# A change to a kernel

A Trainium2 kernel in raw Bass. Each change is traced through the code before it is run; then its result is given, and at the end why.

## The inputs

From the reference program:

~~~python
kernel_name = 'mk_gnn_preln_d4_gnn_r16_3ef119'
~~~

The reference program's inputs, by name, type and shape:

~~~text
x: float32 [6250, 128]
src: int32 [100000]
dst: int32 [100000]
edge_attr_32: float32 [100000, 32]
edge_attr_32_n2: float32 [100000, 32]
edge_attr_64: float32 [100000, 64]
edge_attr_64_n2: float32 [100000, 64]
edge_type_16: int32 [100000]
edge_weight: float32 [100000]
L0_gnn_eps: float32 [1]
L1_gnn_W_node: float32 [128, 128]
L1_gnn_b_node: float32 [128]
L1_gnn_conv_weight: float32 [3, 128, 128]
L1_gnn_w_ih: float32 [384, 128]
L1_gnn_w_hh: float32 [384, 128]
L1_gnn_b_ih: float32 [384]
L1_gnn_b_hh: float32 [384]
L2_gnn_weight: float32 [8, 128, 128]
L2_gnn_comp: float32 [16, 8]
L2_gnn_attn_w1: float32 [320, 128]
L2_gnn_attn_b1: float32 [128]
L2_gnn_attn_w2: float32 [128, 1]
L2_gnn_attn_b2: float32 [1]
L2_gnn_update: float32 [128, 128]
L3_gnn_W: float32 [128, 128]
L3_gnn_b: float32 [128]
~~~

## The kernel

This version passes the check below. Parts that the changes do not touch are left out, as marked.

~~~python
from contextlib import ExitStack, nullcontext
import concourse.bass as bass
from concourse import mybir
ALU = mybir.AluOpType
ACT = mybir.ActivationFunctionType
AX = mybir.AxisListType
F32 = mybir.dt.float32
BF16 = mybir.dt.bfloat16
I32 = mybir.dt.int32
U32 = mybir.dt.uint32
P = 128
D = 128
N = 6250
E = 100000
GN = 4
NG = -(-N // (P * GN))
NT = NG * GN
NP = NT * P
BLK = -(-N // P)
PAD_NODE = BLK * P - 1
R, B = 16, 8
LAYERS = 3
DE, DA = 64, 32
NN_FULL = N // P
N_REST = N - NN_FULL * P
BANK = 512
LN_EPS = 1e-5
TB = 112
NB = 7
# ... lines 30 to 33 left out
S = ET + BLK - 1
RD = 32
# ... lines 36 to 42 left out
EW_P, EW_C = 125, 16
EW_N = E // EW_P
EW_CHUNKS = EW_N // EW_C
PB = 8
PLACES = ET // PB
QB = 16
CH = 4
KC = P // CH
HB = BLK + 1
# ... lines 52 to 66 left out
XT, XC = 3 * GN, 4
LN0, N0, G0, G1, G2, N2, N3 = range(7)
# ... lines 69 to 72 left out
def gnn_kernel(nc, a, out):
# ... lines 74 to 76 left out
    with ExitStack() as ctx:
        def sb(name, shape, dt=F32):
            return ctx.enter_context(nc.sbuf_tensor(name, shape, dt))
        def sem(name):
            return ctx.enter_context(nc.semaphore(name))
# ... lines 82 to 90 left out
        ps = ctx.enter_context(nc.psum_tensor("ps", [P, 8, BANK], F32))
# ... lines 92 to 98 left out
        before = sb("before", [P, P])
# ... lines 100 to 109 left out
        X = sb("X", [P, NT, D])
        HNA = sb("HNA", [P, NT, W1])
        HN = HNA[:, :, 0:D]
        HTA = sb("HTA", [P, NT * W1])
        HT = HTA[:, 0:NP]
        acc3 = HTA[:, :].rearrange("p (t c) -> p t c", c=W1)
        HG = sb("HG", [P, GN, D])
# ... lines 117 to 122 stand in the diff
        nmean = sb("nmean", [P, NT])
        rstd = sb("rstd", [P, NT])
        nbias = sb("nbias", [P, NT])
        mhalf = sb("mhalf", [P, GN])
        inv_s = sb("inv_s", [P, NT])
        big = sb("big", [P, R * D])
        G = sb("G", [P, RD, W1])
        M = sb("M", [P, MR, P])
# ... lines 131 to 141 left out
        cmp = gate[:, :].bitcast(BF16).rearrange("p (b s) -> p b s", s=SW)
        T = HTA[:, 0:SC * 3 * P].rearrange("p (c x) -> p c x", c=SC)
        T_i = T.bitcast(I32)
        T_w = gate[:, 0:SC * P].rearrange("p (c x) -> p c x", c=SC)
        E_w = gate[:, BANK:BANK + SC * P].rearrange("p (c x) -> p c x", c=SC)
# ... lines 147 to 154 left out
        hs_row = gate[0:TB, 0:NB * P].rearrange("p (b c) -> p b c", b=NB)
        hs_i = hs_row.bitcast(I32)
        hs_eq = gate[0:TB, NB * P:NB * P + NB * P // 2].bitcast(BF16).rearrange("p (b c) -> p b c", b=NB)
# ... lines 158 to 173 left out
        chunks = sb("chunks", [P, NB, P])
        sorting = sb("sorting", [P, QB * BLK * 2 + PB * BLK + PB * BLK * 2])
        Qb = sorting[:, 0:2 * QB * BLK].rearrange("p (q c) -> p q c", q=2)
        pq = sorting[:, 2 * QB * BLK:(2 * QB + 2 * PB) * BLK].rearrange("p (q c) -> p q c", q=2)
        oh = sorting[:, (2 * QB + 2 * PB) * BLK:(2 * QB + 3 * PB) * BLK].bitcast(BF16) \
            .rearrange("p (q c) -> p q c", q=2)
        pos_f = sb("pos_f", [P, PB])
        wide = big[0:BLK, 0:2 * NB * P].rearrange("s (k b c) -> s k b c", k=2, b=NB)
        all_w = big[0:BLK, 2 * NB * P:2 * NB * P + P]
        pre_w = gate[0:BLK, 3 * BANK:3 * BANK + NB * P].rearrange("s (b c) -> s b c", b=NB)
        hi_f = gate[:, 0:ET]
        lo_i = gate[:, ET:2 * ET].bitcast(I32)
        lo_f = hs_t[:, 0:ET]
        hi_m = sorting[:, 0:2 * B4 * P].rearrange("p (q k c) -> p q k c", q=2, k=B4)
        lo_m = sorting[:, 2 * B4 * P:4 * B4 * P].rearrange("p (q k c) -> p q k c", q=2, k=B4)
        above = gate[:, ET:ET + KC * HB].rearrange("p (k h) -> p k h", k=KC)
        cix_f = sb("cix_f", [P, KC])
        rel3 = hs_t
        ix_d = ix_src
        b3_i = w_l[:, :].bitcast(I32)
        key3 = sb("key3", [T3_TB, T3_NB])
        under = gate[0:T3_TB, 0:T3_NB * (BLK - 1)].rearrange("p (t h) -> p t h", t=T3_NB)
        t_buf = [g_flat[:, q * R * D:(q + 1) * R * D] for q in range(2)]
        w_node = sb("w_node", [P, D])
        b_node = sb("b_node", [P, 1])
# ... lines 199 to 208 left out
        bb3 = gate[:, 0:S3]
        of_b3 = gate[0:BLK, S3:2 * S3]
        own3 = gate[:, S3:2 * S3]
        end3 = gate[:, 2 * S3:3 * S3]
        pk3 = gate[:, 2 * S3:3 * S3].bitcast(I32)
        low3 = gate[:, 3 * S3:4 * S3].bitcast(I32)
        low3_f = gate[:, 2 * S3:3 * S3]
# ... lines 216 to 223 left out
        w3T = sb("w3T", [P, D])
        b3 = sb("b3", [P, D])
# ... lines 226 to 236 left out
        by_rel = sorting[:, 0:RD * R].rearrange("p (s r) -> p s r", r=R)
# ... lines 238 to 282 left out
        s_g = [sem(f"s_g{u}") for u in range(RD)]
        s_mm = sem("s_mm")
        s_add = sem("s_add")
        s_hold = [sem(f"s_hold{k}") for k in range(3)]
        s_var = sem("s_var")
        s_rs = sem("s_rs")
# ... lines 289 to 294 stand in the diff
        s_a4 = sem("s_a4")
        s_a5 = sem("s_a5")
        s_a6 = sem("s_a6")
        s_a7 = sem("s_a7")
        s_a8 = sem("s_a8")
        s_a9 = sem("s_a9")
        s_a10 = sem("s_a10")
# ... lines 302 to 306 left out
        per = {
            "ln": (1, 1, 0, 0, 1, 1, 0),
            "a1": (0, 1, 1, 1, 1, 0, 1),
            "a3": (0, 1, 3, 3, 3, 1, 1),
            "a4": (0, 1, 3, 3, 3, 0, 0),
            "a5": (0, 1, 1, 1, 1, 0, 0),
            "a6": (0, 1, 1, 1, 0, 0, 1),
            "a7": (0, 0, 0, 0, 1, 1, 0),
            "a8": (0, 0, 2, 2, 2, 0, 1),
# ... lines 316 to 322 stand in the diff
        def stores(phase):
            return b("hst", phase)
        def unrolled(stages):
            deep = max(lag for lag, _ in stages)
            for s in range(NG + deep):
                for lag, step in stages:
                    if 0 <= s - lag < NG:
                        step(s - lag)
        def rounds(eng, r0, r1):
            return nullcontext(r0) if r1 == r0 + 1 else eng.Fori(r0, r1)
        def group(t, g):
# ... lines 334 to 339 stand in the diff
            for c in range(c0, c1):
                t = i * GN + c // 4
                if t < BLK:
                    yield t, c % 4
        PARTS = ((0, 4), (4, 10), (10, 16))
        N_LOADS = 26
        block = ctx.enter_context(nc.Block())
        rows_of = h_rows.rearrange("(t p) d -> p t d", p=P)
        @block.sync
        def _(sp):
            for s in (s_hst, *s_ts):
                sp.sem_inc(s, 16)
            sp.wait_ge(s_pad, 1)
            for k in range(XC - 1):
                at = slice(k * XT, (k + 1) * XT)
                sp.dma_start(X[:, at, :], a["x"][k * XT * P:(k + 1) * XT * P].rearrange("(t p) d -> p t d", p=P)) \
                    .then_inc(s_x[k], 16)
            at = (XC - 1) * XT
            sp.dma_start(X[:, at:NN_FULL, :], a["x"][at * P:NN_FULL * P].rearrange("(t p) d -> p t d", p=P)) \
                .then_inc(s_x[XC - 1], 16)
            sp.dma_start(X[0:N_REST, NN_FULL, :], a["x"][NN_FULL * P:N]).then_inc(s_x[XC - 1], 16)
            def load(dst, src):
                sp.dma_start(dst, src).then_inc(s_w, 16)
# ... lines 363 to 365 left out
            load(w_node[:], a["L1_gnn_W_node"])
            load(b_node[:], a["L1_gnn_b_node"].rearrange("(p c) -> p c", c=1))
# ... lines 368 to 377 left out
            load(b3[:], row(a["L3_gnn_b"], P))
# ... lines 379 to 387 left out
            sp.dma_start(ew_flat[E:EP].rearrange("(p c) -> p c", p=11), zf[0:11, 0:32]).then_inc(s_ews, 16)
            sp.dma_start(by_src[0:ASIDE].rearrange("c k -> (c k)").rearrange("(p k c) -> p k c", p=P, c=T3_TB),
                         zf[:, 0:T3_TB].rearrange("p (k c) -> p k c", k=1).broadcast_to((P, T3_NB, T3_TB))) \
                .then_inc(s_zd, 16)
            with sp.Fori(0, NG) as i:
                sp.wait_ge(s_hg, b("ln", LN0) + i + 1)
                sp.dma_start(rows_of[:, bass.ds(i * GN, GN), :], group(HN, i)).then_inc(s_hst, 16)
            sp.wait_ge(s_tabc, 16 * 12)
            sp.wait_ge(s_list, 1)
            for k in range(2):
                sp.dma_start(rows_i[:, k], tab_i[:, k * P:(k + 1) * P].rearrange("(b p) c -> p b c", p=TB)) \
# ... lines 399 to 401 left out
            def ew_load(c, q):
                at = bass.ds(c * EW_C, EW_C)
                sp.dma_start(za[:, q, 0, :, :], z_dram[:, at, :]).then_inc(s_ewl[q], 16)
                sp.dma_start(za[:, q, 1, :, :], e_dram[:, at, :]).then_inc(s_ewl[q], 16)
            for q in range(2):
                ew_load(q, q)
            with sp.Fori(0, EW_CHUNKS // 2 - 1) as i:
                for q in range(2):
                    sp.wait_ge(s_ewc, 2 * i + q + 1)
                    ew_load(2 * i + 2 + q, q)
            sp.wait_ge(s_ewc, EW_CHUNKS)
            sp.dma_start(ew_flat[0:E].rearrange("(p c) -> p c", p=EW_P), ew_t).then_inc(s_ews, 16)
            def h_store(phase, src, ready, at):
# ... lines 415 to 421 stand in the diff
            q_of = q_flat.rearrange("(j c) -> j c", c=QB * BLK)
            def q_load(j, q):
                sp.dma_start(Qb[:, q, :], q_of[bass.ds(j, 1), :].broadcast_to((P, QB * BLK))) \
                    .then_inc(s_qld[q], 16)
            for q in range(2):
                q_load(q, q)
            for j in range(2, ET // QB):
                sp.wait_ge(s_pl, (j - 1) * (QB // PB))
                q_load(j, j % 2)
            for l in range(LAYERS - 1):
                h_store(G0 + l, lambda i: HS[:], s_a6, b("a6", G0 + l))
            t_out = t_rows.rearrange("(t p r) d -> p t (r d)", p=P, r=R)
            def table_out(h):
                def step(i):
                    for t in range(i * GN + 2 * h, min(BLK, i * GN + 2 * h + 2)):
                        for e in range(2):
                            sp.wait_ge(s_te[e], 1 + 2 * (t + 1))
                        sp.dma_start(t_out[:, t, :], t_buf[t % 2]).then_inc(s_ts[t % 2], 16)
                return step
            def rows_out(i):
                sp.wait_ge(s_hg, b("ln", G2) + i + 1)
                sp.dma_start(rows_of[:, i * GN:(i + 1) * GN, :], HG[:]).then_inc(s_hst, 16)
# ... lines 444 to 455 stand in the diff
                pool.sem_inc(s, 1)
            nc.gpsimd.iota(irow[:], [[1, P]], base=0, channel_multiplier=0,
                           allow_small_or_imprecise_dtypes=True)
            nc.gpsimd.iota(icol[:], [[0, 1]], base=0, channel_multiplier=1,
                           allow_small_or_imprecise_dtypes=True)
            nc.gpsimd.iota(tcol[:], [[TB, NB]], base=0, channel_multiplier=1,
# ... lines 462 to 472 left out
            def gather(to, table, ix):
                return nc.gpsimd.indirect_dma_start(to, None, table, bass.IndirectOffsetOnAxis(ap=ix, axis=0))
# ... lines 475 to 479 left out
            def deviation(phase, i):
                at = slice(i * GN, (i + 1) * GN)
                pool.wait_ge(s_var, b("ln", phase) + i + 1)
                nc.gpsimd.tensor_tensor(rstd[:, at], var_e[:, at], mhalf[:], ALU.pow).then_inc(s_rs, 1)
                pool.wait_ge(s_rs, b("ln", phase) + i + 1)
                nc.gpsimd.tensor_tensor(nbias[:, at], nmean[:, at], rstd[:, at], ALU.mult).then_inc(s_ln, 1)
            placed = [0]
            def scatter(n):
                for c in range(placed[0], min(CHUNKS, placed[0] + n)):
                    v, k = divmod(c, KC)
                    nc.gpsimd.indirect_dma_start(
                        by_src, bass.IndirectOffsetOnAxis(ap=cix[:, c:c + 1], axis=0),
# ... lines 492 to 495 left out
            for i in range(NG):
# ... lines 497 to 501 left out
            pool.wait_ge(s_hst, 16 * stores(N0))
            gather_pass(PASS_L0, 0, S, h_rows, ix_src)
            pool.wait_ge(s_ews, 32)
            pool.wait_ge(s_cnt, 1)
            for i in range(NG):
                deviation(N0, i)
                if i < SC:
# ... lines 509 to 515 stand in the diff
                    pool.wait_ge(s_zd, 16)
                    pool.wait_ge(s_cix, done)
                    pool.wait_ge(s_part, 2 + done)
                for i in range(NG):
                    if per["ln"][ph]:
                        deviation(ph, i)
                    scatter(SCT[ph])
            pool.wait_ge(s_hst, 16 * b("hst", N2))
# ... lines 524 to 537 left out
            for i in range(NG):
                deviation(N2, i)
            pool.wait_ge(s_list, 2)
            pool.wait_ge(s_hst, 16 * stores(N3))
            gather_pass(PASS_L3, 0, S3, h_rows, ix_d)
        @block.tensor
        def _(pe):
# ... lines 545 to 548 left out
            def mm(dst, lhsT, rhs, start=True, stop=True):
                return nc.tensor.matmul(dst, lhsT, rhs, start=start, stop=stop, skip_group_check=True)
            def one_round(k, r, n, extra=None, steps=RD):
                for u in range(steps):
# ... lines 553 to 559 left out
                    mm(ps[:, u % SLOTS, 0:n], M[:, u % MR, :], G[:, u, 0:n]).then_inc(s_mm, 1)
# ... lines 561 to 567 left out
            def staircase(k0, k1, tb, nb, steps):
                unit()
                for c in range(SC):
                    for t in range(nb):
                        mm(ps[:, k1, c:c + 1], cmp[0:tb, t, c * P:(c + 1) * P], ones_b[0:tb, 0:1],
                           start=t == 0, stop=t == nb - 1)
                for t in range(nb):
                    mm(two[:, k0, 0:BANK], ones_b[0:tb, :], cmp[0:tb, t, 0:BANK], start=t == 0, stop=t == nb - 1)
                    last = mm(two[:, k0, BANK:steps], ones_b[0:tb, :], cmp[0:tb, t, BANK:steps],
                              start=t == 0, stop=t == nb - 1)
                last.then_inc(s_tr, 1)
            def by_step(k, of):
                for c in range(SC):
                    last = nc.tensor.transpose(two[:, k, c * P:(c + 1) * P], of(c), ident[:])
                return last
            def by_edge(k, tiles):
                unit()
                for t in range(NB):
                    at = t * TB if t < 4 else BANK + (t - 4) * TB
                    last = nc.tensor.transpose(two[:, k, at:at + TB], tiles[:, t, :], ident[0:TB, 0:TB])
                last.then_inc(s_tr, 1)
            def turn(dst, src, done):
                for j in range(GN):
                    last = nc.tensor.transpose(ps[:, dst, j * P:(j + 1) * P], src(j), ident[:])
                last.then_inc(done, 1)
            def new_h(j):
                return dS[:, j * P:(j + 1) * P]
            for s in (s_a1, s_a3, s_a5, s_a9, s_pm):
# ... lines 596 to 598 left out
            for k in range(3):
                last = by_step(k, lambda c: T[:, c, k * P:(k + 1) * P])
# ... lines 601 to 609 left out
            nc.tensor.transpose(ps[:, 7, 0:D], l3_raw, ident[:]).then_inc(s_tr, 1)
            unit()
            for l in range(LAYERS):
                last = mm(ps[:, 4 + l, 0:3 * D], convT[:, l, :], ihT)
            last.then_inc(s_tr, 1)
            gather_pass(PASS_L0, SORT_AT, NRD, D)
# ... lines 616 to 631 stand in the diff
                last = mm(ps[0:BLK, 6, v:v + 1], cnt[:, 0:BLK, v], ones[0:TB, 0:1])
            last.then_inc(s_tr, 1)
            unit()
            for v in range(NB):
                to = ps[0:TB, 7, v * BLK:(v + 1) * BLK]
                mm(to, before[0:TB, 0:TB], cnt[:, 0:BLK, v], stop=False)
                mm(to, wide[:, 0, v, 0:TB], before4[:, 0:BLK], start=False)
            for v in range(NB):
                mm(ps[:, 6, v * HB:(v + 1) * HB], wide[:, 0, v, :], before[0:BLK, 0:HB])
                to = ps[:, 5, v * HB:(v + 1) * HB]
                mm(to, wide[:, 1, v, :], before[0:BLK, 0:HB], stop=False)
                mm(to, pre_w[:, v, :], ident[0:BLK, 0:HB], start=False)
            mm(ps[:, 4, 0:BLK], all_w, before[0:BLK, 0:BLK])
            mm(ps[0:BLK, 4, BLK:HB], before[0:BLK, 0:BLK], c_all[:]).then_inc(s_tr, 1)
            unit()
            by_step(1, lambda c: E_w[:, c, :]).then_inc(s_tr, 1)
            def place(r, u):
                v = u // PB
                j = (r - PLACE_AT) * (RD // PB) + v
                if u % PB == 3 and not (isinstance(j, int) and j >= PLACES):
                    pe.wait_ge(s_oh, j + 1)
                    mm(ps[:, 4 + v % 2, 0:PB * BLK], before_b[:], oh[:, v % 2, :]).then_inc(s_rk, 1)
            def order(i, rr, u):
# ... lines 655 to 658 left out
                if isinstance(i, int) and 2 * i + part >= NB:
# ... lines 660 to 666 left out
                ins = mm(ps[:, 6 + part, 0:P], hi_m[:, t // B4 % 2, t % B4, :], lo_m[:, t // B4 % 2, t % B4, :],
                         start=c == 0, stop=c == TB - 1)
                if t % B4 == B4 - 1:
                    ins.then_inc(s_pm, 1)
# ... lines 671 to 673 left out
            for l in range(LAYERS):
                pe.wait_ge(s_a10, b("a10", G0 + l))
# ... lines 676 to 680 left out
                elif k == PASS_L1 + 1:
                    with pe.Fori(0, 2) as i:
# ... lines 683 to 688 left out
                def gru_in(i):
                    pe.wait_ge(s_a2, b("a2", ph) + i)
                    turn(4, lambda j: HN[:, bass.ds(i * GN + j, 1), :].rearrange("p t d -> p (t d)"), s_a1)
                def gru_gates(i):
                    pe.wait_ge(s_a4, b("a4", ph) + 3 * i - 2)
# ... lines 694 to 697 left out
                    pe.wait_ge(s_a2, b("a2", ph) + i + 1)
                    mm(bank(0), wc[:, l, 0:D], aT, start=False).then_inc(s_a3, 1)
                    mm(bank(2), wc[:, l, 2 * D:3 * D], aT).then_inc(s_a3, 1)
                    pe.wait_ge(s_a4, b("a4", ph) + 3 * i - 1)
                    mm(bank(1), hhT[:, D:2 * D], feat(i), stop=False)
                    mm(bank(1), wc[:, l, D:2 * D], aT, start=False).then_inc(s_a3, 1)
                def gru_back(i):
                    pe.wait_ge(s_a8, b("a8", ph) + 2 * i + 2)
                    if l < LAYERS - 1:
                        pe.wait_ge(s_a6, b("a6", ph) + i)
                    else:
                        pe.wait_ge(s_a7, b("a7", G2) + i)
                        if i >= 3:
                            pe.wait_ge(s_a10, b("a10", G2) + i - 2)
                    turn(5, new_h, s_a5)
                def next_in(i):
                    pe.wait_ge(s_hg, b("ln", G2) + i + 1)
                    pe.wait_ge(s_a7, b("a7", G2) + min(NG, i + 3))
                    turn(5, lambda j: HG[:, j, :], s_a9)
                def table(part):
                    def step(i):
                        pe.wait_ge(s_a10, b("a10", G2) + i + 1)
                        for t, c in table_parts(i, *PARTS[part]):
                            pe.wait_ge(s_te[1 - c % 2], 1 + 2 * t + c // 2)
                            mm(bank(6 + c % 2), HT[:, t * P:(t + 1) * P], big[:, c * BANK:(c + 1) * BANK]) \
                                .then_inc(s_tm, 1)
                    return step
                if l < LAYERS - 1:
                    unrolled([(0, gru_in), (0, gru_gates), (1, gru_back)])
                else:
                    unrolled([(1, gru_back), (0, gru_in), (4, table(0)), (0, gru_gates), (4, table(1)),
                              (3, next_in), (4, table(2))])
            unit()
            for c, w in ((0, D), (1, D), (2, 2 * DA)):
                last = nc.tensor.transpose(ps[0:w, 4, c * R:(c + 1) * R], erps[:, c * D:c * D + w],
                                           ident[0:R, 0:R])
            last.then_inc(s_tr, 1)
            unit()
            for c, w in ((0, D), (1, D), (2, 2 * DA)):
                last = mm(ps[0:R, 5, 0:D], erT[0:w, c, :], aw1[0:w, c, :], start=c == 0, stop=c == 2)
            last.then_inc(s_tr, 1)
            unit()
            mm(ps[:, 4, 64:64 + R], ones[0:R, :], adiag[:]).then_inc(s_tr, 1)
# ... lines 741 to 743 left out
            for k in range(2):
                mm(two[:, 2 + k, 0:BANK], bounds_w[:, k, :], of_b3[:, 0:BANK])
                last = mm(two[:, 2 + k, BANK:S3], bounds_w[:, k, :], of_b3[:, BANK:S3])
            last.then_inc(s_tr, 1)
# ... lines 748 to 752 left out
            def n2_mm(i):
                pe.wait_ge(s_a7, b("a7", N2) + i)
                for j in range(GN):
                    last = mm(ps[:, 0, j * D:(j + 1) * D], HT[:, bass.ds((i * GN + j) * P, P)], upd[:])
                last.then_inc(s_a3, 1)
            unrolled([(0, n2_mm)])
            pe.wait_ge(s_a7, b("a7", N3))
            gather_pass(PASS_L3, 0, FULL3, W1)
            one_round(PASS_L3, FULL3, W1, steps=S3 - FULL3 * RD)
# ... lines 762 to 774 stand in the diff
        def _(dve):
            V = nc.vector
            class Chain:
                def __init__(self, s):
                    self.s, self.base, self.k, self.at = s, 0, 0, 0
                def __call__(self, ins):
                    self.k += 1
                    ins.then_inc(self.s, 1)
                    dve.wait_ge(self.s, self.at + self.base + self.k)
                def turn(self, i, steps):
                    self.k, self.at = 0, i * steps
                def leave(self, turns, steps):
                    assert self.k == steps
                    self.base, self.k, self.at = self.base + turns * steps, 0, 0
                def part(self, turns, steps, rest):
                    assert self.k == rest
                    self.base, self.k, self.at = self.base + turns * steps + rest, 0, 0
            link, first, norm, last = Chain(s_v), Chain(s_v0), Chain(s_v1), Chain(s_v2)
# ... lines 793 to 797 left out
            def ready(ins):
                ins.then_inc(s_rdy, 1)
# ... lines 800 to 802 left out
            for s in (s_var, s_a6, s_a7, s_a8, s_te[1]):
# ... lines 804 to 809 left out
            V.memset(X[:, NN_FULL:NT, :], 0.0).then_inc(s_pad, 1)
# ... lines 811 to 819 left out
            def steps_of(key, tb, nb, steps, k0, k1, to_b, to_bb):
                for t in range(nb):
                    ins = V.tensor_scalar(cmp[0:tb, t, :], srow[0:tb, :], key[0:tb, t:t + 1], None, ALU.is_gt)
                ready(ins)
                unit_done()
                V.tensor_scalar(tix[:], ps[:, k1, 0:SC], float(tb * nb - 1), None, ALU.min).then_inc(s_tix, 1)
                link(V.scalar_tensor_tensor(to_bb, two[:, k0, 0:steps], -1.0, srow[:, 0:steps], ALU.mult, ALU.add))
# ... lines 827 to 830 left out
            link(V.tensor_tensor(key_f[0:TB, :], key_f[0:TB, :], tcol[0:TB, :], ALU.add))
            steps_of(key_f, TB, NB, S, 0, 4, b_i[:], bb)
            def norm_step(ph, i):
                norm.turn(i, 2)
                dve.sem_inc(s_hold[1], 1)
                for j in range(GN):
                    ins = V.bn_stats(bst[:, j, :], X[:, bass.ds(i * GN + j, 1), :].rearrange("p t d -> p (t d)"))
                norm(ins)
                dve.sem_inc(s_hold[1], 1)
                for j in range(GN):
                    ins = V.bn_aggr(mv[:, j, :], bst[:, j, :])
                norm(ins)
                V.tensor_scalar(var_e[:, bass.ds(i * GN, GN)], mv[:, :, 1], LN_EPS, None, ALU.add)
                V.tensor_scalar(nmean[:, bass.ds(i * GN, GN)], mv[:, :, 0], -1.0, None, ALU.mult) \
                    .then_inc(s_var, 1)
            def xg(i):
                return group(X, i).rearrange("p j d -> p (j d)")
# ... lines 848 to 867 left out
            with dve.Fori(0, NG) as i:
                dve.wait_ge(s_hg, b("ln", LN0) + i + 1)
                V.scalar_tensor_tensor(xg3(i), group(HN, i), eps1[:], xg3(i), ALU.mult, ALU.add).then_inc(s_init, 1)
            dve.wait_ge(s_init, NG)
            def build(k, slot, s, of, weight):
                at = of[:, bass.ds(s, 1)]
                if weight is None:
                    ins = V.tensor_scalar(M[:, slot, :], irow[:], at, None, ALU.is_equal)
                else:
                    ins = V.tensor_scalar(M[:, slot, :], irow[:], at, weight[:, bass.ds(s, 1)],
                                          ALU.is_equal, ALU.mult)
                ins.then_inc(s_m, 1)
# ... lines 880 to 882 left out
            def one_round(k, r, ahead, acc, n, of, weight, blocks, extra=None, steps=RD):
# ... lines 884 to 887 left out
                for u in range(steps):
# ... lines 889 to 893 left out
                    to = acc[:, bass.ds(at_b[u], 1), 0:n].rearrange("p t d -> p (t d)")
                    V.tensor_tensor(to, to, ps[:, u % SLOTS, 0:n], ALU.add).then_inc(s_add, 1)
# ... lines 896 to 902 left out
            def ew_chunk(c, q, turn):
                dve.wait_ge(s_ewl[q], 32 * (turn + 1))
                link(V.tensor_tensor(za[:, q, 0, :, :], za[:, q, 0, :, :], za[:, q, 1, :, :], ALU.mult))
                link(V.tensor_reduce(ew_r[:], za[:, q, 0, :, :], AX.X, ALU.add))
                V.tensor_copy(ew_t[:, bass.ds(c * EW_C, EW_C)], ew_r[:]).then_inc(s_ewc, 1)
            def weigh_and_count(r, u):
                i = r - SORT_AT
                if u == 0:
                    link.turn(i, 6)
                if u % 16 == 7:
                    ew_chunk(i * 2 + u // 16, u // 16, i)
                if u % 16 == 13:
                    h = i * 2 + u // 16
                    link(V.tensor_scalar(hs_eq, hs_row, srow[0:TB, bass.ds(h, 1)], None, ALU.is_equal))
                    V.tensor_reduce(cnt[:, bass.ds(h, 1), :].rearrange("p h b -> p (h b)"), hs_eq, AX.X, ALU.add)
            lead_in(PASS_L0, rel, w_l)
            gather_pass(PASS_L0, 0, SORT_AT, X, D, rel, w_l, b_i)
            def from_pair(to, k):
                V.tensor_copy(to[:, 0:4 * TB], two[:, k, 0:4 * TB])
                return V.tensor_copy(to[:, 4 * TB:ET], two[:, k, BANK:BANK + ET - 4 * TB])
# ... lines 923 to 927 left out
            ready(V.scalar_tensor_tensor(rows[:, 0], rows[:, 0], 2.0 * P, rows[:, 1], ALU.mult, ALU.add))
# ... lines 929 to 939 left out
            ready(V.tensor_copy(w3T[:], ps[:, 7, 0:D]))
            unit_done()
            V.tensor_copy(wc[:], ps[:, 4:4 + LAYERS, 0:3 * D])
            V.tensor_tensor(b_rz[:], b_ih[:, 0:2], b_hh[:, 0:2], ALU.add)
            V.tensor_copy(eix_u[:], eix[:]).then_inc(s_eix, 1)
            link.leave(1, link.k)
            gather_pass(PASS_L0, SORT_AT, NRD, X, D, rel, w_l, b_i, weigh_and_count)
            link.leave(NRD - SORT_AT, 6)
            signal(s_cnt)
# ... lines 949 to 961 stand in the diff
            signal(s_rdy)
            unit_done()
            link(V.tensor_scalar(c_i[:], ps[0:BLK, 6, 0:NB], CH - 1.0, None, ALU.add))
            link(V.tensor_single_scalar(c_i[:], c_i[:], 2, ALU.logical_shift_right))
            link(V.tensor_copy(c_f[:], c_i[:]))
            V.tensor_reduce(c_all[:], c_f[:], AX.X, ALU.add)
            link(V.memset(c_pre[:, 0:1], 0.0))
            for v in range(1, NB):
                link(V.tensor_tensor(c_pre[:, v:v + 1], c_pre[:, v - 1:v], c_f[:, v - 1:v], ALU.add))
            link(V.tensor_scalar(c_rest[:], c_f[:], -1.0, c_all[:], ALU.mult, ALU.add))
            V.tensor_copy(wide[:, 0], lanes(c_f[:], BLK, P))
            V.tensor_copy(wide[:, 1], lanes(c_rest[:], BLK, P))
            V.tensor_copy(pre_w, lanes(c_pre[:], BLK, P))
# ... lines 975 to 981 left out
            V.tensor_tensor(bounds[:, 1:2], c_all[:], ps[0:BLK, 4, BLK:HB], ALU.add)
# ... lines 983 to 991 left out
            def relation(r, u):
                if r < R and u % 4 == 0:
                    at = big[:, r * D:(r + 1) * D]
                    m = u // 4
                    c = comp_b[:, r * B + m:r * B + m + 1]
                    if m == 0:
                        link(V.tensor_scalar(at, basis[:, m, :], c, None, ALU.mult))
                    else:
                        link(V.scalar_tensor_tensor(at, basis[:, m, :], c, at, ALU.mult, ALU.add))
            def one_hots(j, v):
                hs = hs_t[:, bass.ds(j * PB, PB)].rearrange("p (k c) -> p k c", c=1).broadcast_to((P, PB, BLK))
                of = srow[:, 0:BLK].rearrange("p (k c) -> p k c", k=1).broadcast_to((P, PB, BLK))
                to = oh[:, v % 2, :].rearrange("p (k c) -> p k c", k=PB)
                V.tensor_tensor(to, of, hs, ALU.is_equal).then_inc(s_oh, 1)
            def place(r, u):
# ... lines 1007 to 1009 left out
                if u == 0:
                    link.turn(i, 8)
                if isinstance(j, int) and j >= PLACES:
# ... lines 1013 to 1015 left out
                if u % PB == 6:
                    q, half = v // 2, v % 2
                    at = pq[:, half, :]
                    dve.wait_ge(s_rk, j + 1)
                    dve.wait_ge(s_qld[q], 16 * (i + 1))
                    V.tensor_tensor(at, ps[:, 4 + half, 0:PB * BLK],
                                    Qb[:, q, half * PB * BLK:(half + 1) * PB * BLK], ALU.add).then_inc(s_pl, 1)
# ... lines 1023 to 1025 left out
                    V.tensor_copy(pos[:, bass.ds(j * PB, PB)], pos_f[:]).then_inc(s_pos, 1)
            def places(j, q):
                at = bass.ds(j * B4, B4)
                row = irow[:].rearrange("p (k c) -> p k c", k=1).broadcast_to((P, B4, P))
                for t, to, done in ((hi_f, hi_m, s_hi), (lo_f, lo_m, s_lo)):
                    V.tensor_tensor(to[:, q], row, lanes(t[:, at], P, P), ALU.is_equal).then_inc(done, 1)
            def chunk_places(v):
# ... lines 1033 to 1037 left out
                V.tensor_tensor(cix[:, bass.ds(v * KC, KC)], cix_f[:], ccol[:], ALU.add).then_inc(s_cix, 1)
# ... lines 1039 to 1048 left out
            for l in range(LAYERS):
# ... lines 1050 to 1061 left out
                dve.wait_ge(s_zero, 1 + NG * l)
# ... lines 1063 to 1076 left out
                def gru_n(i):
                    first.turn(i, 3)
                    dve.wait_ge(s_a3, b("a3", ph) + 3 * i + 2)
                    dve.wait_ge(s_a4, b("a4", ph) + 3 * i + 1)
                    first(V.scalar_tensor_tensor(tS, bank(3), b_hh[:, 2:3], rS, ALU.add, ALU.mult))
                    V.tensor_tensor(tS, tS, bank(2), ALU.add).then_inc(s_a8, 1)
                def gru_h(i):
                    dve.wait_ge(s_a4, b("a4", ph) + 3 * i + 3)
                    dve.wait_ge(s_a5, b("a5", ph) + i)
                    if l < LAYERS - 1:
                        dve.wait_ge(s_a10, b("a10", ph) + i)
                    first(V.tensor_tensor(dS, feat(i), nS, ALU.subtract))
                    first(V.tensor_tensor(dS, dS, zS, ALU.mult))
                    V.tensor_tensor(dS, dS, nS, ALU.add).then_inc(s_a8, 1)
                def gru_x(i):
                    dve.wait_ge(s_a5, b("a5", ph) + i + 1)
# ... lines 1093 to 1096 left out
                def table_even(part):
                    def step(i):
                        for t, c in table_parts(i, *PARTS[part]):
                            if c % 2 == 0:
                                dve.wait_ge(s_tm, 4 * t + c + 1)
                                dve.wait_ge(s_ts[t % 2], 16 * (1 + t // 2))
                                V.tensor_copy(t_buf[t % 2][:, c * BANK:(c + 1) * BANK], bank(6)).then_inc(s_te[1], 1)
# ... lines 1104 to 1127 left out
            def attention(r):
                at = bass.ds(r * RD, RD)
# ... lines 1130 to 1133 left out
                V.tensor_reduce(a_l[:, at], by_rel, AX.X, ALU.add).then_inc(s_aw, 1)
# ... lines 1135 to 1146 left out
            dve.wait_ge(s_zero, 1 + NG * LAYERS)
# ... lines 1148 to 1153 left out
            link(V.tensor_reduce(key3[:], under, AX.X, ALU.add))
            link(V.tensor_tensor(key3[:], key3[:], tcol3[:], ALU.add))
# ... lines 1156 to 1160 left out
            link(V.scalar_tensor_tensor(bb3, bb3, -1.0, srow[:, 0:S3], ALU.mult, ALU.add))
            V.scalar_tensor_tensor(end3, bb3, -float(P), two[:, 3, 0:S3], ALU.mult, ALU.add)
            link(V.scalar_tensor_tensor(own3, bb3, -float(P), two[:, 2, 0:S3], ALU.mult, ALU.add))
# ... lines 1164 to 1182 left out
            def n2_x(i):
                first.turn(i, 2)
                dve.wait_ge(s_a3, b("a3", N2) + i + 1)
                for j in range(GN):
                    at = bass.ds(i * GN + j, 1)
                    ins = V.scalar_tensor_tensor(tS[:, j * D:(j + 1) * D], ps[:, 0, j * D:(j + 1) * D],
                                                 HNA[:, at, D:W1].rearrange("p t d -> p (t d)"),
                                                 HNA[:, at, 0:D].rearrange("p t d -> p (t d)"), ALU.mult, ALU.add)
                first(ins)
                V.sem_inc(s_a7, 1)
                first(V.scalar_tensor_tensor(xg(i), tS, 0.0, xg(i), ALU.max, ALU.add))
                norm_step(N2, i)
            unrolled([(0, n2_x)])
            first.leave(NG, 2)
            norm.leave(NG, 2)
            lead_in(PASS_L3, rel3, None)
            dve.wait_ge(s_zero, 1 + NG * (LAYERS + 1))
            with dve.Fori(0, FULL3) as r:
                one_round(PASS_L3, r, RD, acc3, W1, rel3, None, b3_i)
            one_round(PASS_L3, FULL3, 0, acc3, W1, rel3, None, b3_i, steps=S3 - FULL3 * RD)
            dve.wait_ge(s_add, SLOTS + PASS_L3 * S + S3)
# ... lines 1204 to 1225 stand in the diff
            def hold(s, value):
                act.wait_ge(s, value)
                act.sem_inc(s_hold[2], 1)
            for s in (s_hg, s_a2, s_a4, s_a10, s_te[0]):
                act.sem_inc(s, 1)
            act.sem_inc(s_part, 2)
# ... lines 1232 to 1238 left out
            def tile_table(to, name):
                act.dma_start(to[0:FULL, :], a[name][0:FULL * P].rearrange("(t c) -> t c", c=P)).then_inc(s_tabc, 16)
                act.dma_start(to[FULL:FULL + 1, 0:REST],
# ... lines 1242 to 1250 left out
            def normalise(ph, dst, free=None):
                def step(i):
                    hold(s_ln, b("ln", ph) + i + 1)
                    if free:
                        free(i)
                    for j in range(GN):
                        ins = A.activation(dst(i, j), X[:, bass.ds(i * GN + j, 1), :].rearrange("p t d -> p (t d)"),
                                           ACT.Relu, bias=nbias[:, bass.ds(i * GN + j, 1)],
                                           scale=rstd[:, bass.ds(i * GN + j, 1)])
                    ins.then_inc(s_hg, 1)
                return step
            def into_hn(i, j):
                return HN[:, bass.ds(i * GN + j, 1), :].rearrange("p t d -> p (t d)")
            def into_hg(i, j):
                return HG[:, j, :]
            unrolled([(0, normalise(LN0, into_hn))])
            act.wait_ge(s_init, NG)
            act.wait_ge(s_hst, 16 * stores(N0))
            zeros = zf[:, 0:1].rearrange("p (t c) -> p t c", t=1)
            A.copy(HNA[:], zeros.broadcast_to((P, NT, W1))).then_inc(s_zero, 1)
            def copy_in(ph):
# ... lines 1272 to 1279 stand in the diff
                    if ph in (G0, G1, G2):
# ... lines 1281 to 1293 stand in the diff
                    act.wait_ge(s_lo, j + 1)
                    q = (part * (TB // B4) + c) % 2
                    for k in range(B4):
                        to = lo_m[:, q, k, :]
                        ins = A.mul(to, to, pk[:, bass.ds(j * B4 + k, 1)])
                    ins.then_inc(s_low, 1)
                v = i * 2 + part
                act.wait_ge(s_pm, 1 + (v + 1) * (TB // B4))
                A.copy(chunks[:, bass.ds(v, 1), :].rearrange("p v c -> p (v c)"), ps[:, 6 + part, 0:P]) \
                    .then_inc(s_part, 1)
            for l in range(LAYERS):
                ph = G0 + l
                if PASS_L1 + l == PASS_L1 + 1:
                    with act.Fori(0, 2) as i:
# ... lines 1308 to 1312 left out
                def gates_rz(i):
                    act.wait_ge(s_a3, b("a3", ph) + 3 * i + 1)
                    if not (isinstance(i, int) and i == 0):
                        act.wait_ge(s_a8, b("a8", ph) + 2 * i)
                    A.activation(rS, bank(0), ACT.Sigmoid, bias=b_rz[:, 0:1]).then_inc(s_a4, 1)
                    act.wait_ge(s_a3, b("a3", ph) + 3 * i + 3)
                    A.activation(zS, bank(1), ACT.Sigmoid, bias=b_rz[:, 1:2]).then_inc(s_a4, 1)
                def gate_n(i):
                    act.wait_ge(s_a8, b("a8", ph) + 2 * i + 1)
                    A.activation(nS, tS, ACT.Tanh, bias=b_ih[:, 2:3]).then_inc(s_a4, 1)
                def keep(i):
                    hold(s_a8, b("a8", ph) + 2 * i + 2)
                    A.copy(feat(i), dS).then_inc(s_a10, 1)
                def hg_used(i):
                    if not (isinstance(i, int) and i == 0):
                        act.wait_ge(s_a9, b("a9", G2) + i)
                    act.wait_ge(s_hst, 16 * (stores(G2) + i))
                def next_copy(i):
                    hold(s_a9, b("a9", G2) + i + 1)
                    A.copy(feat(i), bank(5)).then_inc(s_a10, 1)
                def table_odd(part):
                    def step(i):
                        for t, c in table_parts(i, *PARTS[part]):
                            if c % 2 == 1:
                                act.wait_ge(s_tm, 4 * t + c + 1)
                                act.wait_ge(s_ts[t % 2], 16 * (1 + t // 2))
                                A.copy(t_buf[t % 2][:, c * BANK:(c + 1) * BANK], bank(7)).then_inc(s_te[0], 1)
                    return step
                if l < LAYERS - 1:
                    unrolled([(0, copy_in(ph)), (1, keep), (0, gates_rz), (0, gate_n)])
                else:
                    unrolled([(0, copy_in(ph)), (4, table_odd(0)), (0, gates_rz), (4, table_odd(1)), (0, gate_n),
                              (2, normalise(G2, into_hg, hg_used)), (3, next_copy), (4, table_odd(2))])
            act.wait_ge(s_att, 1)
            A.activation(alog[:, 1:2], alog[:, 0:1], ACT.Sigmoid, bias=ab2[:]).then_inc(s_att, 1)
            with act.Fori(0, NRD) as r:
                act.wait_ge(s_aw, r + 1)
                for u in range(RD):
                    act.wait_ge(s_g[u], 16 * (PASS_L2 * NRD + r + 1))
                    A.mul(G[:, u, 0:D], G[:, u, 0:D], a_l[:, bass.ds(r * RD + u, 1)]).then_inc(s_gs, 1)
            def clean3(i):
                lo, hi = i * GN * W1, (i + 1) * GN * W1
                act.wait_ge(s_a3, b("a3", N2) + min(NG, i + 2))
                A.copy(HTA[:, lo:hi], zf[:, 0:1].broadcast_to((P, hi - lo))).then_inc(s_zero, 1)
# ... lines 1357 to 1378 left out
~~~

## The check

Each version is built for the chip and then run in the instruction-level simulator with its race detector on. The run must end, and the outputs must be finite and agree with the reference within bounds. A version can fail by a data race, a semaphore race, a deadlock, NaN or inf, wrong values, a read of memory that it has not written, or a refusal by the build. The simulator fills memory that was never written with NaN and refuses most reads of bytes that still belong to an earlier tile.

## Change 1, to the kernel above

~~~diff
--- before.py
+++ after.py
@@ -117,6 +117,9 @@
         HS = sb("HS", [P, GN, D])
         gate = sb("gate", [P, T3_NB * SW // 2])
         aT, rS, zS, nS, tS, dS = [gate[:, k * BANK:(k + 1) * BANK] for k in range(6)]
+        aT2 = [aT, gate[:, 6 * BANK:7 * BANK]]
+        HG2 = [HG, gate[:, 3 * BANK:4 * BANK].rearrange("p (j d) -> p j d", j=GN)]
+        HS2 = [HS, gate[:, 4 * BANK:5 * BANK].rearrange("p (j d) -> p j d", j=GN)]
         bst = sb("bst", [P, GN, 6])
         mv = sb("mv", [P, GN, 2])
         var_e = sb("var_e", [P, NT])
@@ -289,6 +292,7 @@
         s_ln = sem("s_ln")
         s_hg = sem("s_hg")
         s_hst = sem("s_hst")
+        s_hs = [sem("s_hs0"), sem("s_hs1")]
         s_a1 = sem("s_a1")
         s_a2 = sem("s_a2")
         s_a3 = sem("s_a3")
@@ -316,7 +320,7 @@
             "a2": (0, 1, 1, 1, 1, 0, 1),
             "a10": (0, 1, 1, 1, 1, 0, 0),
             "a9": (0, 0, 0, 0, 1, 0, 0),
-            "hst": (1, 1, 1, 1, 1, 1, 1),
+            "hst": (1, 0, 1, 1, 1, 1, 0),
         }
         def b(name, phase):
             return 1 + NG * sum(per[name][:phase])
@@ -334,6 +338,7 @@
             return t[:, bass.ds(g * GN, GN), :]
         def feat(g):
             return HT[:, bass.ds(g * GN * P, GN * P)]
+        N0_STORES = ((NG + 1) // 2, NG // 2)
         def bank(k, n=GN * P):
             return ps[:, k, 0:n]
         def table_parts(i, c0, c1):
@@ -415,7 +420,9 @@
                 with sp.Fori(0, NG) as i:
                     sp.wait_ge(ready, i + at + 1)
                     sp.dma_start(rows_of[:, bass.ds(i * GN, GN), :], src(i)).then_inc(s_hst, 16)
-            h_store(N0, lambda i: HS[:], s_a6, b("a6", N0))
+            for i in range(NG):
+                sp.wait_ge(s_a6, b("a6", N0) + i + 1)
+                sp.dma_start(rows_of[:, i * GN:(i + 1) * GN, :], HS2[i % 2][:, :, :]).then_inc(s_hs[i % 2], 16)
             sp.wait_ge(s_qrdy, 1)
             sp.dma_start(q_flat.rearrange("(b p h) -> p b h", p=TB, h=BLK), Q[:]).then_inc(s_qst, 16)
             sp.wait_ge(s_qst, 16)
@@ -444,12 +451,14 @@
             unrolled([(4, table_out(0)), (2, rows_out), (4, table_out(1))])
             h_store(N2, lambda i: group(HN, i), s_hg, b("ln", N2))
             out_of = out[0:NN_FULL * P].rearrange("(t p) d -> p t d", p=P)
-            with sp.Fori(0, NG - 1) as i:
+            for i in range(NG - 1):
                 sp.wait_ge(s_a6, b("a6", N3) + i + 1)
-                sp.dma_start(out_of[:, bass.ds(i * GN, GN), :], HS[:]).then_inc(s_hst, 16)
+                sp.dma_start(out_of[:, i * GN:(i + 1) * GN, :], HS2[i % 2][:, :, :]).then_inc(s_hs[i % 2], 16)
             sp.wait_ge(s_a6, b("a6", N3) + NG)
-            sp.dma_start(out[NN_FULL * P:N], HS[0:N_REST, NN_FULL - (NG - 1) * GN, :]).then_inc(s_hst, 16)
-            sp.wait_ge(s_hst, 16 * (stores(N3) + NG))
+            sp.dma_start(out[NN_FULL * P:N], HS2[(NG - 1) % 2][0:N_REST, NN_FULL - (NG - 1) * GN, :]) \
+                .then_inc(s_hs[(NG - 1) % 2], 16)
+            for q in range(2):
+                sp.wait_ge(s_hs[q], 16 * (N0_STORES[q] + (NG + 1 - q) // 2))
         @block.gpsimd
         def _(pool):
             for s in (s_rs, s_ln):
@@ -509,7 +518,11 @@
                     gather(E_w[:, i, :], ew_flat.rearrange("(t c) -> t c", c=P), tix[:, i:i + 1]).then_inc(s_tg[1], 16)
             for l in range(LAYERS):
                 ph = G0 + l
-                pool.wait_ge(s_hst, 16 * stores(ph))
+                if l == 0:
+                    for q in range(2):
+                        pool.wait_ge(s_hs[q], 16 * N0_STORES[q])
+                else:
+                    pool.wait_ge(s_hst, 16 * stores(ph))
                 gather_pass(PASS_L1 + l, 0, S, h_rows, ix_src)
                 if PASS_L1 + l in PASS_ORDER:
                     done = PASS_ORDER[PASS_L1 + l][1]
@@ -616,16 +629,19 @@
             added((PASS_L0 + 1) * S)
             def n0_in(i):
                 pe.wait_ge(s_hg, b("ln", N0) + i + 1)
-                pe.wait_ge(s_a2, b("a2", N0) + i)
-                turn(4, lambda j: HG[:, j, :], s_a1)
+                if i >= 2:
+                    pe.wait_ge(s_a2, b("a2", N0) + i - 1)
+                turn(4 + 2 * (i % 2), lambda j: HG2[i % 2][:, j, :], s_a1)
             def n0_mm(i):
                 pe.wait_ge(s_a2, b("a2", N0) + i + 1)
-                pe.wait_ge(s_a10, b("a10", N0) + i)
-                mm(bank(0), w_node[:], aT).then_inc(s_a3, 1)
+                if i >= 2:
+                    pe.wait_ge(s_a10, b("a10", N0) + i - 1)
+                mm(bank(i % 2), w_node[:], aT2[i % 2]).then_inc(s_a3, 1)
             def n0_back(i):
                 pe.wait_ge(s_a4, b("a4", N0) + i + 1)
-                pe.wait_ge(s_a6, b("a6", N0) + i)
-                turn(5, new_h, s_a5)
+                if i >= 2:
+                    pe.wait_ge(s_a6, b("a6", N0) + i - 1)
+                turn(5 + 2 * (i % 2), new_h, s_a5)
             unrolled([(0, n0_in), (1, n0_mm), (2, n0_back)])
             unit()
             for v in range(NB):
@@ -762,13 +778,15 @@
             added(PASS_L3 * S + S3)
             def n3_in(i):
                 pe.wait_ge(s_a8, b("a8", N3) + i + 1)
-                pe.wait_ge(s_a2, b("a2", N3) + i)
-                turn(4, lambda j: HG[:, j, :], s_a1)
+                if i >= 2:
+                    pe.wait_ge(s_a2, b("a2", N3) + i - 1)
+                turn(4 + 2 * (i % 2), lambda j: HG2[i % 2][:, j, :], s_a1)
             def n3_mm(i):
                 pe.wait_ge(s_a2, b("a2", N3) + i + 1)
-                pe.wait_ge(s_a6, b("a6", N3) + i)
+                if i >= 2:
+                    pe.wait_ge(s_a6, b("a6", N3) + i - 1)
                 for j in range(GN):
-                    last = mm(ps[:, 0, j * D:(j + 1) * D], aT[:, j * P:(j + 1) * P], w3T[:])
+                    last = mm(ps[:, i % 2, j * D:(j + 1) * D], aT2[i % 2][:, j * P:(j + 1) * P], w3T[:])
                 last.then_inc(s_a3, 1)
             unrolled([(0, n3_in), (1, n3_mm)])
         @block.vector
@@ -949,13 +967,18 @@
             dve.wait_ge(s_add, SLOTS + (PASS_L0 + 1) * S)
             def flat(t):
                 return t[:, :, :].rearrange("p j d -> p (j d)")
+            def n0_rows(i):
+                dve.wait_ge(s_a5, b("a5", N0) + i + 1)
+                if i >= 2:
+                    dve.wait_ge(s_hs[i % 2], 16 * (i // 2))
+                V.tensor_copy(flat(HS2[i % 2]), bank(5 + 2 * (i % 2))).then_inc(s_a6, 1)
             def rows_copy(ph):
                 def step(i):
                     dve.wait_ge(s_a5, b("a5", ph) + i + 1)
                     dve.wait_ge(s_hst, 16 * (stores(ph) + i))
                     V.tensor_copy(flat(HS), bank(5)).then_inc(s_a6, 1)
                 return step
-            unrolled([(0, lambda i: norm_step(N0, i)), (2, rows_copy(N0))])
+            unrolled([(0, lambda i: norm_step(N0, i)), (4, n0_rows)])
             norm.leave(NG, 2)
             def lanes(t, n, m):
                 return t.rearrange("s (b c) -> s b c", c=1).broadcast_to((n, t.shape[1], m))
@@ -1204,22 +1227,24 @@
             link(V.tensor_scalar(inv_s[:], acc3[:, :, D], 1.0, None, ALU.max))
             link(V.reciprocal(inv_s[:], inv_s[:]))
             def n3_y(i):
-                dve.wait_ge(s_a1, b("a1", N3) + i)
+                if i >= 2:
+                    dve.wait_ge(s_a1, b("a1", N3) + i - 1)
                 for j in range(GN):
                     at = bass.ds(i * GN + j, 1)
-                    ins = V.scalar_tensor_tensor(HG[:, j, :], acc3[:, at, 0:D].rearrange("p t d -> p (t d)"),
+                    ins = V.scalar_tensor_tensor(HG2[i % 2][:, j, :], acc3[:, at, 0:D].rearrange("p t d -> p (t d)"),
                                                  inv_s[:, at], HN[:, at, :].rearrange("p t d -> p (t d)"),
                                                  ALU.mult, ALU.add)
                 ins.then_inc(s_a8, 1)
             def n3_out(i):
                 first.turn(i, 1)
                 dve.wait_ge(s_a3, b("a3", N3) + i + 1)
-                dve.wait_ge(s_hst, 16 * (stores(N3) + i))
+                dve.wait_ge(s_hs[i % 2], 16 * (N0_STORES[i % 2] + i // 2))
+                to = HS2[i % 2]
                 for j in range(GN):
-                    ins = V.tensor_tensor(HS[:, j, :], ps[:, 0, j * D:(j + 1) * D], b3[:], ALU.add)
+                    ins = V.tensor_tensor(to[:, j, :], ps[:, i % 2, j * D:(j + 1) * D], b3[:], ALU.add)
                 first(ins)
-                V.tensor_tensor(flat(HS), flat(HS), xg(i), ALU.add).then_inc(s_a6, 1)
-            unrolled([(0, n3_y), (1, n3_out)])
+                V.tensor_tensor(flat(to), flat(to), xg(i), ALU.add).then_inc(s_a6, 1)
+            unrolled([(0, n3_y), (3, n3_out)])
         @block.scalar
         def _(act):
             A = nc.scalar
@@ -1272,8 +1297,10 @@
                 def step(i):
                     act.wait_ge(s_a1, b("a1", ph) + i + 1)
                     if ph in (N0, N3):
-                        if not (isinstance(i, int) and i == 0):
-                            act.wait_ge(s_a3, b("a3", ph) + i)
+                        if i >= 2:
+                            act.wait_ge(s_a3, b("a3", ph) + i - 1)
+                        A.copy(aT2[i % 2], bank(4 + 2 * (i % 2))).then_inc(s_a2, 1)
+                        return
                     elif not (isinstance(i, int) and i == 0):
                         act.wait_ge(s_a3, b("a3", ph) + 3 * i)
                     A.copy(aT, bank(4)).then_inc(s_a2, 1)
@@ -1281,13 +1308,16 @@
                         A.copy(group(HNA, i), zeros.broadcast_to((P, GN, W1))).then_inc(s_zero, 1)
                 return step
             def hg_free(i):
-                act.wait_ge(s_a1, b("a1", N0) + i)
+                if i >= 2:
+                    act.wait_ge(s_a1, b("a1", N0) + i - 1)
+            def into_hg2(i, j):
+                return HG2[i % 2][:, j, :]
             def n0_relu(i):
                 act.wait_ge(s_a5, b("a5", N0) + i)
                 hold(s_a3, b("a3", N0) + i + 1)
-                A.activation(dS, bank(0), ACT.Relu, bias=b_node[:]).then_inc(s_a4, 1)
-                A.activation(feat(i), bank(0), ACT.Relu, bias=b_node[:]).then_inc(s_a10, 1)
-            unrolled([(0, normalise(N0, into_hg, hg_free)), (0, copy_in(N0)), (1, n0_relu)])
+                A.activation(dS, bank(i % 2), ACT.Relu, bias=b_node[:]).then_inc(s_a4, 1)
+                A.activation(feat(i), bank(i % 2), ACT.Relu, bias=b_node[:]).then_inc(s_a10, 1)
+            unrolled([(0, normalise(N0, into_hg2, hg_free)), (1, copy_in(N0)), (2, n0_relu)])
             def order(i, part):
                 for c in range(TB // B4):
                     j = (i * 2 + part) * (TB // B4) + c
~~~

### Trace

1. Hunks in order.
- Aliases: `aT2[1]` = gate 3072:3584, `HG2[1]` = gate 1536:2048 (the bytes of `nS`), `HS2[1]` = gate 2048:2560 (the bytes of `tS`).
- Semaphores `s_hs[0..1]`; the "hst" row loses N0 and N3; `N0_STORES`.
- SP: N0 and N3 stores come from `HS2[i % 2]` and raise `s_hs[i % 2]`, with new final waits.
- Pool: the first gather waits on `s_hs`.
- PE: N0 uses banks 4/6, 0/1 and 5/7; N3 uses 4/6 and 0/1.
- DVE: `n0_rows` at lag 4, `n3_y`, `n3_out` at lag 3.
- ACT: `hg_free`, `copy_in`, `n0_relu` at lags 0, 1, 2.

2. Constants. NG = ceil(6250/512) = 13, BLK = 49, and NB*TB = 784. `N0_STORES` = (7, 6): i = 0,2,..,12 gives 7 and i = 1,..,11 gives 6. The size of `gate` depends on `T3_NB` and `SW`, whose lines are left out, so the bound 3584 cannot be formed. All new operands are SBUF for DMA, and SBUF or PSUM for PE, DVE and ACT, which is legal.

3. Store counts. `n0_rows(2)` waits `s_hs[0]` >= 16, which is store 0. `n0_rows(11)` waits `s_hs[1]` >= 16*5 = 80, which is stores 1,3,5,7,9. Each slot has only one store in flight, because the next on that semaphore is issued after a copy that waited for the previous one. So the multiples of 16 are exact. In N3, `n3_out(0)` waits 112, `n3_out(1)` 96 and `n3_out(12)` 16*13 = 208. The final waits are 16*14 and 16*12, matching 7+7 and 6+6. The last store (i = 12) uses slot 0 and raises `s_hs[0]`. The counts close.

4. `s_hst` base. stores(N0) = 14. stores(G0) = 14 too, since N0 no longer adds. `rows_copy(G0)` at i = 0 waits 16*14, already reached. Is `HS` then still being read by N0's store 12? The pool waits `s_hs[0]` >= 112 before the first layer's gathers, and DVE reaches that copy only after consuming them. That is ordered. `b("hst", N2)` = 1 + 13*4 counts LN0, G0, G1 and G2, which is consistent.

5. N0 deadlock check. PE `n0_in(i)` waits for copy i-2, `n0_mm(i)` for relu i-2, and `n0_back(i)` for row copy i-2. DVE performs row copy i-2 at its step i+2, after `norm_step(i+2)`. Those norm steps need no PE result.
ACT step s runs normalise(s), which needs `n0_in(s-2)`; PE reaches that after `n0_mm(s-3)` (needs copy s-3, ACT step s-2) and `n0_back(s-4)` (needs relu s-4, ACT step s-2). At s = 6: normalise 6 needs in(4); PE's earlier mm(3) needs copy 3 at ACT step 4, and back(2) of step 4 comes after in(4). No cycle is found. At the tail, `n0_back(12)` needs row copy 10, which DVE reaches at step 14. It closes.

6. N0 buffers. `aT2[i%2]` is rewritten after `s_a3` >= b+i-1, so mm(i-2) is complete. `HG2[i%2]` is rewritten after `s_a1` >= b+i-1, so in(i-2) is complete. `dS` is single, but relu i waits `s_a5` >= b+i, so back(i-1) is complete. Bank i%2 is rewritten after `s_a10` reports relu i-2. Bank 4/6 is rewritten after copy i-2. Bank 5/7 is rewritten after row copy i-2. PE and its readers are therefore apart in each bank.

7. N3. `n3_mm(i)` waits for out(i-2), which DVE does at step i+1 after y(i+1); y(i+1) needs in(i-1), which PE has issued before mm(i). At i = 5: out(3) comes after y(6), y(6) needs in(4), and PE does in(4) at step 4. It closes. The ACT call of `copy_in(N3)` is left out, so whether its `i` is a Python integer is not shown. For `HG2[1]` and `HS2[1]` in N3, the earlier gate users (`own3`, `low3`, `tS` in N2) lie before pass L3 in DVE order.

8. Other users of gate near N0. `E_w` is gate 512:1408, gathered by the pool during N0. `HG2[1]` starts at 1536, so they are disjoint. `hs_row` and `hs_eq` end at 1344, also disjoint from the new slots. `pre_w` is `gate[0:BLK, 3 * BANK:3 * BANK + NB * P]` = columns 1536:2432 on partitions 0 to 48. That meets `HG2[1]` (1536:2048) and `HS2[1]` (2048:2560).

9. Is `pre_w` ordered after the last use of `HG2[1]`? Its last reader is PE `n0_in(11)`. DVE has waited `s_a5` for i = 12, whose transposes come after it on PE, and the Trainium skill states that matmuls complete in program order. That overlap closes.

10. Is `pre_w` ordered after the last read of `HS2[1]`? The reader is SP's DMA for i = 11, issued after `s_a6` >= b+12 and finishing with `s_hs[1]` = 96. After `n0_rows(11)` DVE runs `n0_rows(12)`, whose wait is `s_hs[0]` >= 96, the other slot.
Then come `norm.leave`, `signal(s_rdy)`, `unit_done()`, the `c_i`, `c_f`, `c_all`, `c_pre` and `c_rest` steps, two `wide` copies, and `V.tensor_copy(pre_w, lanes(c_pre[:], BLK, P))`. These lines are printed without a gap. None waits on `s_hs[1]` >= 96.

11. Could a transitive order exist? `unit_done()` follows a PE unit. PE's printed waits in N0 are on `s_hg`, `s_a2`, `s_a10`, `s_a4` and `s_a6`, none raised by a DMA of this phase. The only waits that include 96 on `s_hs[1]` are the pool's before the L1 gather and the N3 ones; DVE consumes those gathers only after `pre_w`. Store 12 completing would not prove store 11 complete either: per the Trainium skill's page on DMA, two DMAs through the same queue are unordered, and only the completion semaphore shows landing. Also, `s_hs[0]` at 96 is only store 10.
So DMA 11 reads gate 2048:2432 on partitions 0 to 48 while DVE may write the same bytes. Before the change `HS` was a tensor of its own, so no such wait was needed.

12. Weighing. The slot handshakes, store counts, banks and loops close. The unordered pair is the read of `HS2[1]` by N0's store 11 against DVE's write of `pre_w`. It is missing on every schedule. In time the store may finish during the small DVE steps, in which case values come out right, but no order covers it. The forecast is a data race reported at the `pre_w` copy, with a small remainder for a detector that sees only actual overlap.

Verdict before the run: it fails with a data race (chance of passing: 13 in 100).

### Result

The version failed with a data race.

~~~text
RaceCondition: Single-core race (core 0)
WRITE(gate) without proper synchronization with prior op READ(gate) that updates s_hs1 to 96, but this WRITE only waited on s_hs1 >= 80. The prior op is SDMA packets on HWDGE queue of SP (qSPDynamicHW) engines 0,1,2,3,4,5,6,7,8,9,10,11,12,13,14,15 (#160 on engine 0).
Prior Instruction I-178 :  SP DMACopy wait:S[s_a6]>=13 out=[dt.float32@h_rows_set+720896:[[128, 128], [16384, 4], [1, 128]]] in=[dt.float32@gate_set+2048:[[3584, 128], [128, 4], [1, 128]]] queue=qSPDynamicHW mode=Copy oob_is_err=True cce_op=AluOpType.bypass single_packet=False ant_dge_precooked=True  update:S[s_hs1]+=16
Current Instruction I-30649 : DVE TensorCopy out=[dt.float32@gate_set+1536:[[3584, 49], [1, 896]]] in=[dt.float32@c_pre_set:[[7, 49], [1, 7], [0, 128]]] 
~~~

## Trying a fix

Steps 10 and 11 found this. I-178 is store 11, raising `s_hs1` to 96; its read starts at gate 2048. I-30649 is the `pre_w` copy from 1536 on 49 partitions, covered only to 80. A DVE wait for 96 must precede it.

~~~diff
--- before.py
+++ after.py
@@ -995,4 +995,5 @@
             V.tensor_copy(wide[:, 0], lanes(c_f[:], BLK, P))
             V.tensor_copy(wide[:, 1], lanes(c_rest[:], BLK, P))
+            dve.wait_ge(s_hs[1], 16 * N0_STORES[1])
             V.tensor_copy(pre_w, lanes(c_pre[:], BLK, P))
             link(V.tensor_copy(all_w, c_all[:].broadcast_to((BLK, P))))
~~~

The wait is for 16 * 6 = 96, the full count of the odd stores, and those need only row copies already issued, so no cycle arises. The N3 increments come after this wait in DVE order through `s_a6`. Store 12 reads `HS`, outside gate. Later gate writers on DVE are covered too. The remaining risk is a second fault in left-out gate users or in N3, which the first run may not have reached. Chance of passing: 84 in 100.

The patched version passed the check.

The run confirms that one wait closes the reported pair and that no further fault shows in the simulator; the patched version was not run on a chip. The patch cures the fault: DVE now waits for store 11 before it writes `pre_w`. It gives up the overlap of that write and the DVE steps after it with store 11, and keeps all of the change. The wait could also stand directly after the N0 `unrolled` call.

## Why change 1 failed

The deciding rule is that a write over bytes that a DMA reads has to be ordered after that read, most simply by a wait for the DMA's full completion count. The message shows that DVE had waited only for `s_hs1` >= 80, and its wait for 96 on `s_hs[0]` covers stores up to 10, which were issued before store 11. Before the change `HS` was a tensor of its own, and no N0 store read the gate columns under `pre_w`.

Nothing ordered the pair on a chip either, so a late store could have put `c_pre` values into `h_rows`, which later gathers read.

The trace in hindsight. The forecast was right, by the right cause. Steps 8 and 10 decided it, and they hold, as does the conclusion of step 11 that nothing orders the pair. Step 11 goes too far in calling two DMAs through the same queue unordered. Within one ring a later packet's write comes after an earlier packet's read. Stores 11 and 12 have the same shape and queue, so the full count of store 12 would show that the reads of store 11 were over. DVE did not wait for that count either before `pre_w`.

Step 5 is false in "PE reaches that after `n0_mm(s-3)`", in adding `n0_back(s-4)` to what comes before `n0_in(s-2)`, and in "PE's earlier mm(3)". With `unrolled([(0, n0_in), (1, n0_mm), (2, n0_back)])`, PE step 4 runs in(4), then mm(3), then back(2); what precedes in(4) is mm(2) and back(1). The conclusion of no cycle stands.

Step 2 left the bound open; the message's gate row of 3584 settles it, since `aT2[1]` ends exactly there. Step 7 rested on the left-out `copy_in(N3)` call, and step 8's 1408 on the left-out `SC`. The patched version, which keeps the slots and counts, supports the conclusions of steps 3 to 7 in the simulator.

To carry over. When a DMA source moves from its own tensor into slots of a shared scratch tensor, list every later view of those bytes and check that each engine's first write there is ordered after the last store's read of each slot, by its own wait or through another engine. A wait that covers only stores issued before that last one does not give this order.
